# Layer norm, routed expert layers and linear attention over 4096 tokens

A Trainium2 kernel in raw Bass, and a series of changes to it. Each change is traced through the code, then its result is given.

The kernel normalises 4096 tokens in 8 blocks of 512, routes each token to two of eight experts, runs the expert layer, then linear attention, then a second expert pass. Each engine has one instruction stream: PE does products and transposes into PSUM banks, the scalar engine does activations and copies, Vector does statistics, splits and sums, Pool does powers, row scatters and gathers, and the sync engine issues bulk loads and stores. `x_tok` stays in SBUF as the running residual, and `xn_new`, `mv` and `rstdh` are single buffers reused by the 16 layer-norm turns listed in `LN_ORDER`. Semaphores that count upward order everything across engines, and each turn, step or block waits for its own count.

## The inputs

The reference program's inputs, by name, type and shape:

~~~text
L0_attn_x: float32 [4, 1024, 128]
L0_attn_Wq: float32 [128, 1024]
L0_attn_bq: float32 [1024]
L0_attn_Wk: float32 [128, 1024]
L0_attn_bk: float32 [1024]
L0_attn_Wv: float32 [128, 1024]
L0_attn_bv: float32 [1024]
L0_attn_Wo: float32 [1024, 128]
L0_attn_bo: float32 [128]
L0_ffn_gate_w: float32 [8, 128]
L0_ffn_expert_bias: float32 [8]
L0_ffn_w_up: float32 [8, 512, 128]
L0_ffn_w_down: float32 [8, 128, 512]
~~~

## The kernel

This version passes the check below. Parts that the changes do not touch are left out, as marked.

~~~python
from contextlib import ExitStack
import numpy as np
import concourse.bass as bass
from concourse import mybir
P = 128
B, T, D = 4, 1024, 128
NTOK = B * T
NTILE = NTOK // P
TPB = 4
BLK = TPB * P
NBLK = NTOK // BLK
E, I, TOPK = 8, 512, 2
CH = I // P
SLOTS, NPAIR, NTABLE = 24 * 2 * P, 23, 24
PAIR = 2
NP = CH // PAIR
NPB = E * NP
H, DH = 16, 64
HD = H * DH
NHP = HD // P
VZ = DH + 1
UPB = T // BLK
LN_EPS, GATE_EPS, DEN_EPS = 1e-5, 1e-6, 1e-6
# ... lines 24 to 26 left out
ALU = mybir.AluOpType
ACT = mybir.ActivationFunctionType
AX_X = mybir.AxisListType.X
RMAX = bass.bass_isa.ReduceOp.max
CORE = 2.0 ** -23
ONE = 2.0 ** 14
QKV_SCALE = 2.0 ** 9
FEATURE = 2.0 ** -14
BIAS_ONE = 2.0 ** 11
XSCALE = 4096.0
W_UP, W_DOWN, W_QKV, W_OUT = range(4)
def constants():
# ... lines 39 to 41 left out
    trig_rows = np.concatenate([np.tile(cos, (DH, 1)), np.tile(sin, (DH, 1))], 0)
# ... lines 43 to 46 left out
    slot_tile = np.tile((np.arange(NTABLE) * 2 * P).astype(f), (P, 1))
    keep = np.tile((np.arange(E * NTILE // 2) % (NTILE // 2) != 0).astype(f), (P, 1))
    digit = np.tile((8.0 ** (np.arange(NTABLE) % 8)).astype(f), (P, 1))
    below = (np.arange(P)[:, None] < np.arange(P)[None, :]).astype(f)
    return {
# ... lines 52 to 56 left out
        "c_rank": np.tile(np.arange(E, 0, -1, dtype=f), (P, 1)),
    }
def at_least(eng, sem, value):
    if isinstance(value, int) and value <= 0:
        return
    eng.wait_ge(sem, value)
def build(nc, d):
    with ExitStack() as ctx:
        def sb(name, shape, dt=F32):
            return ctx.enter_context(nc.sbuf_tensor(name, shape, dt))
        def sem(name):
            return ctx.enter_context(nc.semaphore(name))
# ... lines 69 to 125 left out
        rt_tile = sb("rt_tile", [P, NTABLE])
        slot_idx = sb("slot_idx", [P, 2, 2, NTILE // 2], U32)
        tile_e = sb("tile_e", [P, 2, 3], I32)
        rt_pack = sb("rt_pack", [P, 3])
        digit = sb("digit", [P, NTABLE])
        zt = sb("zt", [P, TPB, D])
        st6 = sb("st6", [P, TPB, 6])
        mv = sb("mv", [P, TPB, 2])
        var4 = sb("var4", [P, TPB])
        rstdh = sb("rstdh", [P, TPB])
        fmv = sb("fmv", [P, TPB, 2])
        fst6 = sb("fst6", [P, TPB, 6])
        fvar4 = sb("fvar4", [P, TPB])
        frstdh = sb("frstdh", [P, TPB])
        first_st6 = sb("first_st6", [P, NTILE, 6])
        first_mv = sb("first_mv", [P, NTILE, 2])
        first_var4 = sb("first_var4", [P, NTILE])
        first_rstdh = sb("first_rstdh", [P, NTILE])
        minus_half = sb("minus_half", [P, NTILE])
        xn_new = sb("xn_new", [P, TPB, D])
        xT32 = sb("xT32", [P, BLK])
        arena_a = sb("arena_a", [P, 4096])
        arena_b = sb("arena_b", [P, 4096])
        arena_c = sb("arena_c", [P, 7520])
        def carve(arena):
            at = [0]
            def take(n, dt=F32):
                words = n * mybir.dt.size(dt) // 4
                view = arena[:, at[0]:at[0] + words]
                at[0] += words
                assert at[0] <= arena.shape[1], at[0]
                return view if dt == F32 else view.bitcast(dt)
            return take
        take = carve(arena_c)
# ... lines 160 to 193 left out
        bank = [ctx.enter_context(nc.psum_tensor(f"bank{i}", [P, 2, BLK], F32)) for i in range(4)]
# ... lines 195 to 198 left out
        ps_tr = bank[3][:, 1, :]
        ps_so = bank[0]
        ps_st = bank[1]
        ps_pj = [bank[2][:, 0, :], bank[2][:, 1, :]]
        ps_op = bank[3][:, 0, :]
        in_x = [sem("in_x0"), sem("in_x1")]
        in_up, in_dn, in_att = sem("in_up"), sem("in_dn"), sem("in_att")
        in_const, in_tab = sem("in_const"), sem("in_tab")
        out_done = sem("out_done")
        zeroed = sem("zeroed")
        bias_zeroed = sem("bias_zeroed")
        const_ready = sem("const_ready")
        first_stats, first_mean, first_var, first_rstd, first_norm, first_tr, first_hi = (
            sem(f"first_{n}") for n in "stats mean var rstd norm tr hi".split())
        max_part, max_all = sem("max_part"), sem("max_all")
        scale_step = sem("scale_step")
        scale_ready = sem("scale_ready")
        split_hi = sem("split_hi")
        w_up_ready, w_dn_ready, w_att_ready = sem("w_up_ready"), sem("w_dn_ready"), sem("w_att_ready")
        arena_free = sem("arena_free")
        ln_read, ln_mean, ln_var, ln_rstd, ln_norm = (sem(f"ln_{n}") for n in "read mean var rstd norm".split())
        ln_tr, ln_hi, ln_lo = (sem(n) for n in ("ln_tr", "ln_hi", "ln_lo"))
        gate_mm, gate_read = sem("gate_mm"), sem("gate_read")
        gate_step, gate_exp, gate_in = sem("gate_step"), sem("gate_exp"), sem("gate_in")
        mask_ready, route_mm, route_step, route_read, route_done = (
            sem(n) for n in "mask_ready route_mm route_step route_read route_done".split())
        xhl_hi, xhl_lo = sem("xhl_hi"), sem("xhl_lo")
        xs_zero = [sem("xs_zero0"), sem("xs_zero1")]
# ... lines 227 to 238 left out
        def give(eng, *sems):
            for s in sems:
                eng.sem_inc(s, 1)
        def wait_apart(eng, sem, value):
            eng.wait_ge(sem, value)
            eng.sem_inc(passed, 1)
        block = ctx.enter_context(nc.Block())
        def blk_cols(n):
            return bass.ds(n * BLK, BLK)
        def tile_of(t3, n, t):
            return t3[:, bass.ds(n * TPB + t, 1), :].rearrange("p a d -> p (a d)")
        HALF = NTILE // 2
        TPI = 8
        def first_ln_stats(v, half):
            v.wait_ge(in_x[half], 16)
            for t in range(half * HALF, (half + 1) * HALF):
                i = nc.vector.bn_stats(first_st6[:, t, :], x_tok[:, t, :])
            i.then_inc(first_stats, 1)
            v.wait_ge(first_stats, half + 1)
            for t in range(half * HALF, (half + 1) * HALF):
                i = nc.vector.bn_aggr(first_mv[:, t, :], first_st6[:, t, :])
            i.then_inc(first_mean, 1)
            v.wait_ge(first_mean, half + 1)
            tiles = slice(half * HALF, (half + 1) * HALF)
            nc.vector.tensor_scalar(first_var4[:, tiles], first_mv[:, tiles, 1], LN_EPS, 4.0, ALU.add, ALU.mult
                                    ).then_inc(first_var, 1)
        def first_ln_power(g, half):
            g.wait_ge(first_var, half + 1)
            tiles = slice(half * HALF, (half + 1) * HALF)
            nc.gpsimd.tensor_tensor(first_rstdh[:, tiles], first_var4[:, tiles], minus_half[:, tiles], ALU.pow
                                    ).then_inc(first_rstd, 1)
        def first_ln_apply(v, half):
            v.wait_ge(first_rstd, half + 1)
            with v.Fori(half * HALF // TPI, (half + 1) * HALF // TPI) as i:
                for t in range(TPI):
                    tile = bass.ds(i * TPI + t, 1)
                    op = nc.vector.tensor_scalar(
                        xnh[:, tile, :].rearrange("p a d -> p (a d)"), x_tok[:, tile, :].rearrange("p a d -> p (a d)"),
                        first_mv[:, tile, 0:1].rearrange("p a s -> p (a s)"), first_rstdh[:, tile],
                        ALU.subtract, ALU.mult)
                    if t % TPB == TPB - 1:
                        op.then_inc(first_norm, 1)
        def first_transpose(pe):
            pe.wait_ge(in_const, 16 * len(small))
            for n in range(NBLK):
                pe.wait_ge(first_norm, n + 1)
                for t in range(TPB):
                    i = nc.tensor.transpose(ps_first[n][:, t * P:(t + 1) * P], xnh[:, n * TPB + t, :], ident[:])
                i.then_inc(first_tr, 1)
            for n in range(NBLK):
                pe.wait_ge(first_hi, n + 1)
                for t in range(TPB):
                    i = nc.tensor.matmul(ps_first[n][:, t * E:(t + 1) * E], first_xT32[n][:, t * P:(t + 1) * P],
                                         gate_sb[:], start=True, stop=True)
                i.then_inc(gate_mm, 1)
        def first_copy(act):
            for n in range(NBLK):
                act.wait_ge(first_tr, n + 1)
                nc.scalar.activation(first_xT32[n], ps_first[n], ACT.Copy, scale=XSCALE).then_inc(first_hi, 1)
        def first_logits(v):
            for n in range(NBLK):
                v.wait_ge(gate_mm, n + 1)
                read_logits(v, n, ps_first[n], 2.0 / XSCALE)
        def read_logits(v, n, ps, scale=2.0):
            nc.vector.scalar_tensor_tensor(
                logits[:, bass.ds(n * TPB, TPB), :], ps[:, 0:TPB * E].rearrange("p (t e) -> p t e", t=TPB), scale,
                gbias[:].unsqueeze(1).to_broadcast([P, TPB, E]), ALU.mult, ALU.add).then_inc(gate_read, 1)
        EARLY = NBLK // 2
        LN_ORDER = [(0, n) for n in range(EARLY)]
        for n in range(EARLY):
            LN_ORDER += [(1, n), (0, EARLY + n)]
        LN_ORDER += [(1, n) for n in range(EARLY, NBLK)]
        def turn(r, n):
            return LN_ORDER.index((r, n))
        def ln_stats(v, r, n):
            for t in range(TPB):
                i = nc.vector.bn_stats(st6[:, t, :], tile_of(x_tok, n, t))
            i.then_inc(ln_read, 1)
            v.wait_ge(ln_read, turn(r, n) + 1)
            for t in range(TPB):
                i = nc.vector.bn_aggr(mv[:, t, :], st6[:, t, :])
            i.then_inc(ln_mean, 1)
            v.wait_ge(ln_mean, turn(r, n) + 1)
            nc.vector.tensor_scalar(var4[:], mv[:, :, 1], LN_EPS, 4.0, ALU.add, ALU.mult).then_inc(ln_var, 1)
        def ln_power(g, r, n):
            g.wait_ge(ln_var, turn(r, n) + 1)
            nc.gpsimd.tensor_tensor(rstdh[:], var4[:], minus_half[:, 0:TPB], ALU.pow).then_inc(ln_rstd, 1)
        def ln_apply(v, r, n):
            v.wait_ge(ln_rstd, turn(r, n) + 1)
            v.wait_ge(ln_hi, turn(r, n) + 1)
            for t in range(TPB):
                i = nc.vector.tensor_scalar(xn_new[:, t, :], tile_of(x_tok, n, t), mv[:, t, 0:1], rstdh[:, t:t + 1],
                                            ALU.subtract, ALU.mult)
            i.then_inc(ln_norm, 1)
        def ln_transpose(pe, r, n):
            pe.wait_ge(ln_norm, turn(r, n) + 1)
            for t in range(TPB):
                i = nc.tensor.transpose(ps_tr[:, t * P:(t + 1) * P], xn_new[:, t, :], ident[:])
            i.then_inc(ln_tr, 1)
        def ln_copy(act, r, n):
            if turn(r, n):
                r_was, n_was = LN_ORDER[turn(r, n) - 1]
                if r_was:
                    act.wait_ge(gate_mm, NBLK + n_was + 1)
                else:
                    act.wait_ge(ln_lo, n_was + 2)
            act.wait_ge(ln_tr, turn(r, n) + 1)
            nc.scalar.activation(xT32[:], ps_tr, ACT.Copy)
            if r:
                half, at = divmod(n, NBLK // 2)
                nc.scalar.activation(xhl[:, half, at * TPB:(at + 1) * TPB, 0:D], xn_new[:], ACT.Copy, scale=XSCALE)
                nc.scalar.activation(xnh[:, n * TPB:(n + 1) * TPB, :], xn_new[:], ACT.Copy).then_inc(ln_hi, 1)
            else:
                nc.scalar.activation(xT_hi[:, blk_cols(n)], ps_tr, ACT.Copy, scale=XSCALE).then_inc(ln_hi, 1)
        def ln_low(v, n):
            v.wait_ge(ln_hi, turn(0, n) + 2)
            nc.vector.scalar_tensor_tensor(xT_lo[:, blk_cols(n)], xT32[:], XSCALE, xT_hi[:, blk_cols(n)],
                                           ALU.mult, ALU.subtract).then_inc(ln_lo, 1)
        def ln_split(v, n):
            half, at = divmod(n, NBLK // 2)
            tiles = slice(at * TPB, (at + 1) * TPB)
            v.wait_ge(ln_hi, turn(1, n) + 2)
            nc.vector.scalar_tensor_tensor(xhl[:, half, tiles, D:2 * D], xn_new[:], XSCALE, xhl[:, half, tiles, 0:D],
                                           ALU.mult, ALU.subtract).then_inc(xhl_lo, 1)
        def gate_product(pe, n):
            pe.wait_ge(ln_hi, turn(1, n) + 2)
            for t in range(TPB):
                i = nc.tensor.matmul(ps_tr[:, t * E:(t + 1) * E], xT32[:, t * P:(t + 1) * P], gate_sb[:],
                                     start=True, stop=True)
            i.then_inc(gate_mm, 1)
        def gate_logits(v, r, n):
            v.wait_ge(gate_mm, r * NBLK + n + 1)
            read_logits(v, n, ps_tr)
        GATE_BEFORE = (0, 1, 3, 5, 7, 9, 11, 13, 15, 17)
        GATE_STEPS = 19
        GATE_PIECES = 10
# ... lines 375 to 379 left out
            def then(ins):
                ins.then_inc(gate_step, 1)
                step[0] += 1
                v.wait_ge(gate_step, step[0])
            def col(c):
                return gcol[:, c, tiles]
            def wide(c):
                return col(c).unsqueeze(2).to_broadcast([P, HALF, E])
# ... lines 388 to 424 left out
        def gating_exp(act, i):
            tiles = slice((i % 2) * HALF, (i % 2 + 1) * HALF)
            act.wait_ge(gate_in, i + 1)
            nc.scalar.activation(gw[:, tiles, :], gt[:, tiles, :], ACT.Exp).then_inc(gate_exp, 1)
        def route_product(pe, i):
            pe.wait_ge(mask_ready, i + 1)
            if i:
                pe.wait_ge(route_read, i)
            mask = rt_mask[:].rearrange("p e t -> p (e t)")
            nc.tensor.matmul(ps_tr[:, 0:P], below_b[:], mask, start=True, stop=True)
            nc.tensor.matmul(ps_tr[:, P:2 * P], ones_b[:], mask, start=True, stop=True).then_inc(route_mm, 1)
        ROUTE_STEPS = 16
        def route(v, i):
# ... lines 438 to 440 left out
            def then(ins):
                ins.then_inc(route_step, 1)
                step[0] += 1
                v.wait_ge(route_step, step[0])
            def flat(t3):
                return t3[:].rearrange("p e t -> p (e t)")
# ... lines 447 to 449 left out
            nc.vector.tensor_scalar(rt_int[:], rt_incl[:, :, HALF - 1], float(2 * P - 1), None, ALU.add)
            nc.vector.tensor_tensor(flat(rt_base), flat(rt_incl), ps_tr[:, 0:P], ALU.add).then_inc(route_read, 1)
            v.wait_ge(route_read, i + 1)
            nc.vector.tensor_tensor(flat(rt_base), flat(rt_base), flat(rt_tot), ALU.subtract)
# ... lines 454 to 472 left out
        def stored(g, slot):
            return 16 * len([x for x in range(g) if x % 3 == slot])
        def split_high(act, i):
            half = i % 2
            act.wait_ge(first_norm, (NBLK // 2) * (half + 1))
            nc.scalar.activation(xhl[:, half, :, 0:D], xnh[:, half * HALF:(half + 1) * HALF, :], ACT.Copy, scale=XSCALE
                                 ).then_inc(xhl_hi, 1)
        def split_low(v, i):
            half = i % 2
            v.wait_ge(xhl_hi, i + 1)
            nc.vector.scalar_tensor_tensor(xhl[:, half, :, D:2 * D], xnh[:, half * HALF:(half + 1) * HALF, :], XSCALE,
                                           xhl[:, half, :, 0:D], ALU.mult, ALU.subtract).then_inc(xhl_lo, 1)
        def scatter(g, i, tiles):
            half, k = i % 2, i // 2
            if tiles[0] == 0:
                g.wait_ge(xhl_lo, (1, 2, 2 + NBLK // 2, 2 + NBLK)[i])
                g.wait_ge(route_done, i + 1)
                if k == 0:
                    g.wait_ge(xs_zero[half], 16)
            for t in tiles:
                for choice in range(2):
                    nc.gpsimd.indirect_dma_start(
                        d["xs"][half], bass.IndirectOffsetOnAxis(slot_idx[:, half, choice, t:t + 1], axis=0),
                        xhl[:, half, t, :], None).then_inc(scat[half], 16)
        def add_input(g, i):
            tiles = slice((i % 2) * HALF, (i % 2 + 1) * HALF)
            nc.gpsimd.tensor_tensor(x_tok[:, tiles, :], x_tok[:, tiles, :], xnh[:, tiles, :], ALU.add
                                    ).then_inc(f["x_sum"], 1)
        def rows_of(q):
            if EARLY <= q < NBLK:
                late = xhl[:, 1, :, :].rearrange("p (b t) f -> p b (t f)", b=2)[:, q % 2, :].bitcast(F32)
                return late.rearrange("p (t s f) -> p t s f", t=TPB, s=2)
            return yg[q % 2]
        def gather(g, q, parts=range(2 * TPB)):
            i, half = q // 4, (q // 4) % 2
            if 0 in parts:
                if q % 4 == 0:
                    for slot in range(3):
                        g.wait_ge(out_ys[slot], stored(NPAIR * (i + 1), slot))
                if q > 1:
                    g.wait_ge(f["comb_done"], q - 1)
            for part in parts:
                t, choice = divmod(part, 2)
                at = (q % 4) * TPB + t
                nc.gpsimd.indirect_dma_start(
                    rows_of(q)[:, t, choice, :], None, d["ys"][half],
                    bass.IndirectOffsetOnAxis(slot_idx[:, half, choice, at:at + 1], axis=0)).then_inc(gath[q % 2], 16)
        def finish_power(g, q):
            g.wait_ge(f["fin_var"], q + 1)
            nc.gpsimd.tensor_tensor(frstdh[:], fvar4[:], minus_half[:, 0:TPB], ALU.pow).then_inc(f["fin_rstd"], 1)
        def combine(v, q):
            tile0 = (q % 8) * TPB
# ... lines 525 to 542 left out
                i = nc.vector.bn_aggr(fmv[:, t, :], fst6[:, t, :])
            i.then_inc(f["fin_ag"], 1)
            v.wait_ge(f["fin_ag"], q + 1)
            nc.vector.tensor_scalar(fvar4[:], fmv[:, :, 1], LN_EPS, 4.0, ALU.add, ALU.mult).then_inc(f["fin_var"], 1)
        def finish_apply(v, q):
            tiles = slice((q % 8) * TPB, (q % 8 + 1) * TPB)
            v.wait_ge(f["fin_rstd"], q + 1)
            for t in range(TPB):
                i = nc.vector.tensor_scalar(zt[:, t, :], zt[:, t, :], fmv[:, t, 0:1], frstdh[:, t:t + 1],
                                            ALU.subtract, ALU.mult)
            i.then_inc(f["fin_z"], 1)
            v.wait_ge(f["fin_z"], q + 1)
            v.wait_ge(f["x_sum"], q // 4 + 1)
            nc.vector.tensor_tensor(x_tok[:, tiles, :], x_tok[:, tiles, :], zt[:], ALU.add).then_inc(f["fin_x"], 1)
        def spread(p, lag):
            return p >= lag and (p - lag) % 4 == 0 and (p - lag) // 4 < NBLK // 2
        PAIRS_AND_MORE = NPAIR + 8
        def ffn_pe(pe, k):
            def turn_in(G):
                pe.wait_ge(in_xs[G % 3], 16 * (G // 3 + 1))
                if G:
                    pe.wait_ge(f["x_copied"], G)
                for part in range(2):
                    for s in range(2):
                        at = (2 * part + s) * P
                        i = nc.tensor.transpose(ps_x[:, at:at + P], xs_in[G % 3][:, s, part * D:(part + 1) * D], ident_h[:])
                i.then_inc(f["x_tr"], 1)
            def expert_at(packs, p):
                at = ((packs[p // 8] >> (3 * (p % 8))) & 7) * I
                return nc.s_assert_within(at, 0, (E - 1) * I, skip_runtime_bounds_check_because="three bits")
# ... lines 573 to 604 left out
            for i in (2 * k, 2 * k + 1):
# ... lines 606 to 609 left out
                for p in range(PAIRS_AND_MORE if i % 2 else NPAIR + 2):
                    G = NPAIR * i + p
# ... lines 612 to 629 left out
        def ffn_act(act, k):
            for i in (2 * k, 2 * k + 1):
                for p in range(PAIRS_AND_MORE if i % 2 else NPAIR):
                    G = NPAIR * i + p
                    if p < NPAIR:
                        act.wait_ge(f["up_done"], G + 1)
                        if G > 1:
                            act.wait_ge(f["lo_done"], G - 1)
                        nc.scalar.activation(h32[G % 2], ps_pre[G % 2][:, :, :].rearrange("p c t -> p (c t)"), ACT.Gelu,
                                             scale=s_pre[:, 0:1]).then_inc(f["gelu_done"], 1)
                        act.wait_ge(f["gelu_done"], G + 1)
                        if G > 3:
                            act.wait_ge(f["down_done"], G - 3)
                        nc.scalar.activation(h_hi[G % 4], h32[G % 2], ACT.Copy, scale=s_h[:, 0:1]
                                             ).then_inc(f["hi_act"], 1)
                    if k == 0 and i % 2 and spread(p, 14):
                        ln_copy(act, 0, (p - 14) // 4)
                    if k and i % 2 == 0:
                        if p == 2:
                            ln_copy(act, 1, NBLK - 1)
                        if p == 4:
                            gating_exp(act, 3)
        def ffn_dve(v, k):
            def copy_in(G):
                v.wait_ge(f["x_tr"], G + 1)
                if G > 1:
                    v.wait_ge(f["up_done"], G - 1)
                nc.vector.tensor_copy(xs_T[G % 2], ps_x).then_inc(f["x_copied"], 1)
            def low(G):
                v.wait_ge(f["hi_act"], G + 1)
                nc.vector.scalar_tensor_tensor(h_lo[G % 4], h32[G % 2], s_h[:, 0:1], h_hi[G % 4], ALU.mult, ALU.subtract
                                               ).then_inc(f["lo_done"], 1)
            def take_y(G):
                v.wait_ge(f["down_done"], G + 1)
                if G > 2:
                    v.wait_ge(out_ys[G % 3], 16 * (G // 3))
                nc.vector.tensor_copy(y_sb[G % 3].rearrange("p s f -> p (s f)"), ps_y[G % 2]).then_inc(f["y_used"], 1)
            for i in (2 * k, 2 * k + 1):
                copy_in(NPAIR * i)
                copy_in(NPAIR * i + 1)
                for p in range(PAIRS_AND_MORE if i % 2 else NPAIR + 2):
# ... lines 671 to 700 left out
                    if i % 2 and k == 0 and spread(p, 12):
                        ln_apply(v, 0, (p - 12) // 4)
                    if i % 2 and k == 0 and spread(p, 15):
                        ln_low(v, (p - 15) // 4)
            if k:
# ... lines 706 to 708 left out
        def ffn_pool(g, k):
            def finishing(q, power, norm):
                gather(g, q)
                if power is not None:
                    finish_power(g, power)
                if k == 0 and norm is not None:
                    ln_power(g, 0, norm % 8)
            if k == 0:
                scatter(g, 0, range(0, 10))
                reduce_largest(g, 2, 9, 2)
                scatter(g, 0, range(10, HALF))
                scatter(g, 1, range(0, HALF))
                add_input(g, 0)
                add_input(g, 1)
            else:
                ln_power(g, 1, NBLK - 1)
                add_input(g, 2)
                scatter(g, 3, range(0, HALF))
                add_input(g, 3)
            q = 8 * k
            finishing(q, None, None)
            finishing(q + 1, q, None)
            finishing(q + 2, q + 1, q)
            finishing(q + 3, q + 2, q + 1)
            for b in (2, 3):
                if b == 3:
                    finish_power(g, q + 3)
                if k == 0:
                    ln_power(g, 0, b)
            if k:
                finishing(q + 4, None, None)
                finishing(q + 5, q + 4, None)
                finishing(q + 6, q + 5, None)
                finishing(q + 7, q + 6, None)
                finish_power(g, q + 7)
        def ffn_sync(sp, k):
            def load(G):
                i, p = divmod(G, NPAIR)
                if p == 0:
                    sp.wait_ge(scat[i % 2], 16 * 2 * HALF * (k + 1))
                    if i == 2:
                        sp.wait_ge(a["sc_done"], NHP * NBLK)
# ... lines 751 to 755 left out
            def store(G):
                i, p = divmod(G, NPAIR)
                sp.wait_ge(f["y_used"], G + 1)
                rows = d["ys"][i % 2][2 * P * p:2 * P * (p + 1), :]
                sp.dma_start(rows.rearrange("(s p) f -> p s f", p=P), y_sb[G % 3]).then_inc(out_ys[G % 3], 16)
# ... lines 761 to 773 left out
            if k:
                rows = d["out"].rearrange("(t p) d -> p t d", p=P)
                for n in range(NBLK):
                    sp.wait_ge(f["fin_x"], 8 + n + 1)
                    tiles = slice(n * TPB, (n + 1) * TPB)
                    sp.dma_start(rows[:, tiles, :], x_tok[:, tiles, :]).then_inc(out_done, 16)
        def last_step(n):
            return NHP * n + NHP - 1
        def run_of(u, hp):
            return s_run[:, bass.ds(u, 1), hp, :].rearrange("p u f -> p (u f)")
        def three(dst, lhs, rhs, first, last):
            nc.tensor.matmul(dst, lhs[0], rhs[0], start=first, stop=False, skip_group_check=True)
            nc.tensor.matmul(dst, lhs[0], rhs[1], start=False, stop=False, skip_group_check=True)
            return nc.tensor.matmul(dst, lhs[1], rhs[0], start=False, stop=last, skip_group_check=True)
# ... lines 788 to 814 left out
        def rest_of_v(pe, hp, s):
            pe.wait_ge(a["v_hi_done"], s + 1)
            nc.tensor.matmul(ps_pj[(5 * hp + 4) % 2].rearrange("p (c f) -> p c f", f=DH), minus_i[:], v_hi[:, :, 0:DH],
                             start=False, stop=True, skip_group_check=True).then_inc(a["v_rest"], 1)
        def attention_pe(pe):
# ... lines 820 to 825 left out
            def transpose_out(s):
                pe.wait_ge(a["o32_done"], s + 2)
                for c in range(TPB):
                    i = nc.tensor.transpose(ps_tr[:, c * P:(c + 1) * P],
                                            o32[:, c, :, :].rearrange("p h f -> p (h f)"), ident[:])
                i.then_inc(a["otr_done"], 1)
            def project_out(hp, s):
                pe.wait_ge(a["ot_lo_done"], s + 1)
                for c in range(TPB):
                    o_t = tuple(oT[:, part * BLK + c * P:part * BLK + (c + 1) * P] for part in range(2))
                    i = three(ps_op[:, c * P:(c + 1) * P], o_t, (wo_hi[:, hp, :], wo_lo[:, hp, :]),
                              hp == 0 and c == 0, hp == NHP - 1 and c == TPB - 1)
                i.then_inc(a["op_done"], 1)
            def step_body(n, hp):
# ... lines 840 to 864 left out
                if hp:
                    if hp == 5 and n:
                        pe.wait_ge(ln_hi, turn(1, n - 1) + 2)
                    if hp == 6:
                        pe.wait_ge(gate_read, NBLK + n)
                    transpose_out(s - 1)
                else:
                    if n > 0:
                        if 1 < n <= EARLY + 1:
                            pe.wait_ge(ln_hi, turn(0, EARLY + n - 2) + 2)
                        if n == 6:
                            pe.wait_ge(route_read, 3)
# ... lines 877 to 934 left out
        def attention_act(act):
            def relu_q(hp, s, js):
                act.wait_ge(a["q_trig_done"], s)
                for j in js:
# ... lines 939 to 941 left out
                    nc.scalar.activation(dst, ps_pj[(5 * hp + j) % 2], ACT.Relu, bias=bias, scale=FEATURE
                                         ).then_inc(a["q_evac"], 1)
            def high(dst, src, ready, value, done, scale=1.0):
                act.wait_ge(ready, value)
                nc.scalar.activation(dst, src, ACT.Copy, scale=scale).then_inc(done, 1)
            def k_high(s):
                high(k_hi, k_trig, a["k_trig_done"], s + 1, a["k_hi_done"])
            def v_high(hp, s):
                high(v_hi[:, :, 0:DH], ps_pj[(5 * hp + 4) % 2].rearrange("p (c f) -> p c f", f=DH),
                     a["pv_done"], s + 1, a["v_hi_done"], FEATURE)
            def v_low(hp, s):
                act.wait_ge(a["v_rest"], s + 1)
                nc.scalar.activation(v_lo[:, :, 0:DH], ps_pj[(5 * hp + 4) % 2].rearrange("p (c f) -> p c f", f=DH), ACT.Copy,
                                     scale=FEATURE).then_inc(a["v_lo_done"], 1)
            def q_high(s):
                high(q_hi, arena_a[:, 0:2 * BLK], a["q_trig_done"], s + 1, a["q_hi_done"])
            def copy_out(s):
                act.wait_ge(a["otr_done"], s + 1)
                nc.scalar.activation(oT[:, 0:BLK], ps_tr, ACT.Copy).then_inc(a["ot_copied"], 1)
            def ahead(n, hp, do):
                if hp < NHP - 1:
                    do(hp + 1)
                else:
                    if n < NBLK - 1:
                        do(0)
# ... lines 967 to 974 left out
            for b in range(B):
                for u in range(UPB):
                    n = b * UPB + u
                    for hp in range(NHP):
# ... lines 979 to 985 left out
                        nc.scalar.activation(s_hi[:, 0:2 * VZ], run_of(u, hp), ACT.Copy)
                        nc.scalar.activation(s_hi[:, 2 * VZ:], s_pref, ACT.Copy).then_inc(a["s_hi_done"], 1)
                        ahead(n, hp, lambda to: relu_q(to, s + 1, (2,)))
                        if hp:
# ... lines 990 to 1016 left out
            def k_low(s):
                v.wait_ge(a["k_hi_done"], s + 1)
                nc.vector.tensor_tensor(k_lo, k_trig, k_hi, ALU.subtract).then_inc(a["k_lo_done"], 1)
            def out_low(s):
                v.wait_ge(a["ot_copied"], s + 1)
                nc.vector.tensor_tensor(oT[:, BLK:2 * BLK], ps_tr, oT[:, 0:BLK], ALU.subtract
                                        ).then_inc(a["ot_lo_done"], 1)
            def ahead(n, u, hp, do):
                if hp < NHP - 1:
                    do(u, hp + 1)
                else:
                    if n < NBLK - 1:
                        do(1 - u, 0)
# ... lines 1030 to 1114 left out
        def add_attention(v, n):
            x = x_tok[:, bass.ds(n * TPB, TPB), :].rearrange("p t d -> p (t d)")
            v.wait_ge(a["op_done"], NHP * n + NHP)
            nc.vector.scalar_tensor_tensor(x, ps_op, s_att[:, 0:1], x, ALU.mult, ALU.add).then_inc(a["att_sum"], 1)
        def attention_pool(g):
            def trig_q(u, s):
                at_least(g, a["q_lo_done"], s)
                wait_apart(g, a["q_evac"], 3 * s + 2)
                for h in range(2):
                    i = nc.gpsimd.tensor_tensor(q_trig[h], q_relu[h], trig_rows[:, bass.ds(u * BLK, BLK)], ALU.mult)
                i.then_inc(a["q_trig_done"], 1)
            def add_bias(p):
                wait_apart(g, a["att_sum"], p + 2)
                x = x_tok[:, bass.ds(p * TPB, TPB), :]
                nc.gpsimd.tensor_tensor(x, x, bo_row[:].unsqueeze(1).to_broadcast([P, TPB, D]), ALU.add
                                        ).then_inc(a["att_x"], 1)
            g.wait_ge(in_tab, 16 * TABLES)
            trig_q(0, 0)
            for b in range(B):
                for u in range(UPB):
                    n = b * UPB + u
                    for hp in range(NHP):
                        s = NHP * n + hp
                        g.wait_ge(a["q_hi_done"], s + 1)
                        nc.gpsimd.tensor_tensor(q_lo, arena_a[:, 0:2 * BLK], q_hi, ALU.subtract
                                                ).then_inc(a["q_lo_done"], 1)
                        g.wait_ge(a["s_hi_done"], s + 1)
                        nc.gpsimd.tensor_tensor(s_lo[:, 0:2 * VZ], run_of(u, hp), s_hi[:, 0:2 * VZ], ALU.subtract)
                        nc.gpsimd.tensor_tensor(s_lo[:, 2 * VZ:], s_pref, s_hi[:, 2 * VZ:], ALU.subtract
                                                ).then_inc(a["s_lo_done"], 1)
                        if hp < NHP - 1:
                            trig_q(u, s + 1)
                        else:
                            if n < NBLK - 1:
                                trig_q(1 - u, s + 1)
                        if hp == 0:
                            if n > 0:
                                add_bias(n - 1)
                        if hp == 1:
                            if n > 0:
                                ln_power(g, 1, n - 1)
                        if n < EARLY:
                            gather(g, EARLY + n, (hp,))
                        if 0 < n <= EARLY and hp == 1:
                            finish_power(g, EARLY + n - 1)
                        if 0 < n <= EARLY and hp == 4:
                            ln_power(g, 0, EARLY + n - 1)
                        at = 8 * (n - 6) + hp - 1
                        if at >= 0:
                            scatter(g, 2, (at + 1,) if at else (0, 1))
            add_bias(NBLK - 1)
        TINY = float(2.0 ** -99)
        def largest_of(v, col, src, last=False):
            i = nc.vector.tensor_reduce(largest[:, col:col + 1], src, AX_X, ALU.max, apply_absolute_value=True)
            if last:
                i.then_inc(max_part, 1)
        def reduce_largest(g, c0, c1, k):
            g.wait_ge(max_part, k + 1)
            nc.gpsimd.partition_all_reduce(largest_all[:, c0:c1], largest[:, c0:c1], P, RMAX).then_inc(max_all, 1)
        chain = [0]
        def link(v, ins):
            ins.then_inc(scale_step, 1)
            chain[0] += 1
            v.wait_ge(scale_step, chain[0])
        def power_of_two(v, col, src):
            at = slice(col, col + 1)
            link(v, nc.vector.tensor_scalar(s_tmp[:, 0:1], src, TINY, None, ALU.max))
            link(v, nc.vector.tensor_scalar(pow2[:, at].bitcast(I32), s_tmp[:, 0:1].bitcast(I32), 0x7F800000, None,
                                            ALU.bitwise_and))
            link(v, nc.vector.reciprocal(rpow2[:, at], pow2[:, at]))
            link(v, nc.vector.tensor_scalar(s_w[:, at], rpow2[:, at], QKV_SCALE if col == W_QKV else 2.0 ** 14, None,
                                            ALU.mult))
        flat_dn_hi, flat_dn_lo = (w[:].rearrange("p c d -> p (c d)") for w in (wdn_hi, wdn_lo))
        def scale_up(v):
            v.wait_ge(max_all, 1)
            power_of_two(v, W_UP, largest_all[:, 0:1])
            link(v, nc.vector.tensor_scalar(s_pre[:], pow2[:, W_UP:W_UP + 1], 2.0 ** -25, None, ALU.mult))
            nc.vector.tensor_scalar(s_h[:], rpow2[:, W_UP:W_UP + 1], 2.0 ** 7, None, ALU.mult).then_inc(scale_ready, 1)
        def scale_down(v):
            v.wait_ge(max_all, 2)
            power_of_two(v, W_DOWN, largest_all[:, 1:2])
            link(v, nc.vector.tensor_scalar(s_tmp[:, 1:2], pow2[:, W_DOWN:W_DOWN + 1], 2.0 ** -21, None, ALU.mult))
            nc.vector.tensor_tensor(s_y[:], s_tmp[:, 1:2], pow2[:, W_UP:W_UP + 1], ALU.mult).then_inc(scale_ready, 1)
        def expert_weights_high(act, k):
            hi, raw, col = ((wup_hi[:], arena_a[:], W_UP), (flat_dn_hi, arena_b[:], W_DOWN))[k]
            act.wait_ge(scale_ready, k + 1)
            nc.scalar.activation(hi, raw, ACT.Copy, scale=s_w[:, col:col + 1]).then_inc(split_hi, 1)
        def expert_weights_low(v, col):
            hi, lo, raw, ready = ((wup_hi[:], wup_lo[:], arena_a[:], w_up_ready),
                                  (flat_dn_hi, flat_dn_lo, arena_b[:], w_dn_ready))[col]
            v.wait_ge(split_hi, col + 1)
            nc.vector.scalar_tensor_tensor(lo, raw, s_w[:, col:col + 1], hi, ALU.mult, ALU.subtract).then_inc(ready, 1)
        ATT_SETUP_SLOTS = ((0, 0), (0, 2), (0, 4), (0, 6), (0, 10), (0, 12), (0, 14),
                           (1, 0), (1, 6), (1, 8), (1, 10), (1, 12))
        LINKS, LINKS_BEFORE = 10, (0, 0, 0, 0, 0, 16, 17, 18, 19, 20, 22, 28, 33)
        def attention_weights(v, j):
            chain[0] = LINKS + LINKS_BEFORE[j]
            raw = [arena_a[:, i * HD:(i + 1) * HD] for i in range(4)]
            s_qkvw, s_outw = s_w[:, W_QKV:W_QKV + 1], s_w[:, W_OUT:W_OUT + 1]
            def both(hi, lo, src, scale):
                link(v, nc.vector.tensor_scalar(hi, src, scale, None, ALU.mult))
                return nc.vector.scalar_tensor_tensor(lo, src, scale, hi, ALU.mult, ALU.subtract)
# ... lines 1217 to 1264 left out
        TABLES = len(tables)
        def clear(sp, half):
            rows = d["xs"][half].rearrange("(p t a) f -> p t (a f)", p=P, a=4)
            sp.dma_start(rows, zeros.unsqueeze(1).to_broadcast([P, SLOTS // (4 * P), 8 * P])).then_inc(xs_zero[half], 16)
        @block.sync
        def _(sp):
            x = d["x"].rearrange("(t p) d -> p t d", p=P)
            for half in range(2):
                tiles = slice(half * HALF, (half + 1) * HALF)
                sp.dma_start(x_tok[:, tiles, :], x[:, tiles, :]).then_inc(in_x[half], 16)
            sp.dma_start(arena_a[:], d["w_up"]).then_inc(in_up, 16)
            sp.dma_start(arena_b[:], d["w_down"]).then_inc(in_dn, 16)
# ... lines 1277 to 1287 left out
        @block.scalar
        def _(act):
            for dst, src in small:
                act.dma_start(dst, src).then_inc(in_const, 16)
            give(act, ln_hi)
            first_copy(act)
            split_high(act, 0)
            split_high(act, 1)
            gating_exp(act, 0)
            expert_weights_high(act, W_UP)
            gating_exp(act, 1)
            expert_weights_high(act, W_DOWN)
            ffn_act(act, 0)
            attention_act(act)
            ffn_act(act, 1)
        @block.gpsimd
        def _(g):
            give(g, a["s_lo_done"])
            nc.gpsimd.memset(minus_half[:], -0.5)
            nc.gpsimd.memset(bias_one[:], 0.0).then_inc(bias_zeroed, 1)
            g.wait_ge(bias_zeroed, 1)
            nc.gpsimd.memset(bias_one[0:2, :], BIAS_ONE)
            nc.gpsimd.memset(ones_b[:], 1.0)
            nc.gpsimd.memset(ones8[:], 1.0).then_inc(zeroed, 1)
            nc.gpsimd.memset(zeros, 0.0).then_inc(zeroed, 1)
            g.wait_ge(zeroed, 2)
            first_ln_power(g, 0)
            first_ln_power(g, 1)
            reduce_largest(g, 0, 1, 0)
            reduce_largest(g, 1, 2, 1)
            ffn_pool(g, 0)
            attention_pool(g)
            ffn_pool(g, 1)
        @block.vector
        def _(v):
            give(v, ln_lo, a["s_ready"], a["o32_done"], a["att_sum"])
            first_ln_stats(v, 0)
            first_ln_stats(v, 1)
            first_ln_apply(v, 0)
            first_ln_apply(v, 1)
            v.wait_ge(in_up, 16)
# ... lines 1329 to 1339 left out
            nc.vector.tensor_copy(below_b[:], route_raw[:, at + E * NTILE // 2:at + E * NTILE // 2 + P])
            nc.vector.tensor_copy(digit[:], route_raw[:, at + E * NTILE // 2 + P:]).then_inc(const_ready, 1)
            v.wait_ge(const_ready, 1)
            first_logits(v)
# ... lines 1344 to 1357 left out
        def _(pe):
            first_transpose(pe)
            pe.wait_ge(const_ready, 1)
            pe.wait_ge(gate_read, NBLK)
            ffn_pe(pe, 0)
            attention_pe(pe)
            ffn_pe(pe, 1)
_ORDER = ("x", "wq", "wk", "wv", "wo", "bq2", "bkT", "bk", "bv", "bo", "gate_w", "gbias", "w_up", "w_down")
def kernel(L0_attn_x, L0_attn_Wq, L0_attn_bq, L0_attn_Wk, L0_attn_bk, L0_attn_Wv, L0_attn_bv, L0_attn_Wo, L0_attn_bo,
# ... lines 1367 to 1386 left out
    d = {n: nc.dram_tensor(f"in_{n}", v.shape, mybir.dt.from_np(v.dtype), kind="ExternalInput").ap()
         for n, v in arrays.items()}
    d["xs"] = [nc.dram_tensor(f"xs{i}", (SLOTS, 2 * D), F16, kind="Internal").ap() for i in range(2)]
    d["ys"] = [nc.dram_tensor(f"ys{i}", (NPAIR * 2 * P, D), F32, kind="Internal").ap() for i in range(2)]
    d["out"] = nc.dram_tensor("out_x", (NTOK, D), F32, kind="ExternalOutput").ap()
# ... lines 1392 to 1395 left out
~~~

## The check

Each version is built for the chip and then run in the instruction-level simulator with its race detector on. The run must end, and the outputs must be finite and agree with the reference within bounds. A version can fail by a data race (a PSUM bank conflict among them), a semaphore race, a deadlock, NaN or inf, wrong values, a read of memory that it has not written, or a refusal by the build. The simulator fills memory that was never written with NaN and refuses most reads of bytes that still belong to an earlier tile.

## Change 1, to the kernel above

This one passes the check and is taken as given; a later change starts from it.

~~~diff
--- before.py
+++ after.py
@@ -208,8 +208,8 @@
         zeroed = sem("zeroed")
         bias_zeroed = sem("bias_zeroed")
         const_ready = sem("const_ready")
-        first_stats, first_mean, first_var, first_rstd, first_norm, first_tr, first_hi = (
-            sem(f"first_{n}") for n in "stats mean var rstd norm tr hi".split())
+        first_stats, first_mean, first_var, first_rstd, first_norm, first_tr, first_hi, first_line = (
+            sem(f"first_{n}") for n in "stats mean var rstd norm tr hi line".split())
         max_part, max_all = sem("max_part"), sem("max_all")
         scale_step = sem("scale_step")
         scale_ready = sem("scale_ready")
~~~

## Change 2, on top of change 1

This one passes the check and is taken as given; later changes start from it.

~~~diff
--- before.py
+++ after.py
@@ -141,6 +141,7 @@
         first_mv = sb("first_mv", [P, NTILE, 2])
         first_var4 = sb("first_var4", [P, NTILE])
         first_rstdh = sb("first_rstdh", [P, NTILE])
+        first_gain, first_shift = sb("first_gain", [P, NTILE]), sb("first_shift", [P, NTILE])
         minus_half = sb("minus_half", [P, NTILE])
         xn_new = sb("xn_new", [P, TPB, D])
         xT32 = sb("xT32", [P, BLK])
@@ -267,6 +268,22 @@
             tiles = slice(half * HALF, (half + 1) * HALF)
             nc.gpsimd.tensor_tensor(first_rstdh[:, tiles], first_var4[:, tiles], minus_half[:, tiles], ALU.pow
                                     ).then_inc(first_rstd, 1)
+        def first_ln_line(g, half):
+            g.wait_ge(first_rstd, half + 1)
+            tiles = slice(half * HALF, (half + 1) * HALF)
+            nc.gpsimd.tensor_scalar(first_gain[:, tiles], first_rstdh[:, tiles], 1.0, None, ALU.add)
+            nc.gpsimd.tensor_scalar(first_shift[:, tiles], first_rstdh[:, tiles], -1.0, None, ALU.mult
+                                    ).then_inc(first_line, 1)
+            g.wait_ge(first_line, 2 * half + 1)
+            nc.gpsimd.tensor_tensor(first_shift[:, tiles], first_shift[:, tiles], first_mv[:, tiles, 0], ALU.mult
+                                    ).then_inc(first_line, 1)
+        def first_sum(act, half):
+            act.wait_ge(first_line, 2 * half + 2)
+            act.wait_ge(first_norm, (NBLK // 2) * (half + 1))
+            for t in range(half * HALF, (half + 1) * HALF):
+                i = nc.scalar.activation(x_tok[:, t, :], x_tok[:, t, :], ACT.Identity, bias=first_shift[:, t:t + 1],
+                                         scale=first_gain[:, t:t + 1])
+            i.then_inc(f["x_sum"], 1)
         def first_ln_apply(v, half):
             v.wait_ge(first_rstd, half + 1)
             with v.Fori(half * HALF // TPI, (half + 1) * HALF // TPI) as i:
@@ -326,6 +343,8 @@
         def ln_apply(v, r, n):
             v.wait_ge(ln_rstd, turn(r, n) + 1)
             v.wait_ge(ln_hi, turn(r, n) + 1)
+            if turn(r, n) and LN_ORDER[turn(r, n) - 1][0]:
+                v.wait_ge(f["x_sum"], 2 + LN_ORDER[turn(r, n) - 1][1] + 1)
             for t in range(TPB):
                 i = nc.vector.tensor_scalar(xn_new[:, t, :], tile_of(x_tok, n, t), mv[:, t, 0:1], rstdh[:, t:t + 1],
                                             ALU.subtract, ALU.mult)
@@ -346,8 +365,8 @@
             nc.scalar.activation(xT32[:], ps_tr, ACT.Copy)
             if r:
                 half, at = divmod(n, NBLK // 2)
-                nc.scalar.activation(xhl[:, half, at * TPB:(at + 1) * TPB, 0:D], xn_new[:], ACT.Copy, scale=XSCALE)
-                nc.scalar.activation(xnh[:, n * TPB:(n + 1) * TPB, :], xn_new[:], ACT.Copy).then_inc(ln_hi, 1)
+                nc.scalar.activation(xhl[:, half, at * TPB:(at + 1) * TPB, 0:D], xn_new[:], ACT.Copy, scale=XSCALE
+                                     ).then_inc(ln_hi, 1)
             else:
                 nc.scalar.activation(xT_hi[:, blk_cols(n)], ps_tr, ACT.Copy, scale=XSCALE).then_inc(ln_hi, 1)
         def ln_low(v, n):
@@ -494,10 +513,10 @@
                     nc.gpsimd.indirect_dma_start(
                         d["xs"][half], bass.IndirectOffsetOnAxis(slot_idx[:, half, choice, t:t + 1], axis=0),
                         xhl[:, half, t, :], None).then_inc(scat[half], 16)
-        def add_input(g, i):
-            tiles = slice((i % 2) * HALF, (i % 2 + 1) * HALF)
-            nc.gpsimd.tensor_tensor(x_tok[:, tiles, :], x_tok[:, tiles, :], xnh[:, tiles, :], ALU.add
-                                    ).then_inc(f["x_sum"], 1)
+        def add_input(g, n):
+            g.wait_ge(ln_norm, turn(1, n) + 1)
+            x = x_tok[:, n * TPB:(n + 1) * TPB, :]
+            nc.gpsimd.tensor_tensor(x, x, xn_new[:], ALU.add).then_inc(f["x_sum"], 1)
         def rows_of(q):
             if EARLY <= q < NBLK:
                 late = xhl[:, 1, :, :].rearrange("p (b t) f -> p b (t f)", b=2)[:, q % 2, :].bitcast(F32)
@@ -552,7 +571,7 @@
                                             ALU.subtract, ALU.mult)
             i.then_inc(f["fin_z"], 1)
             v.wait_ge(f["fin_z"], q + 1)
-            v.wait_ge(f["x_sum"], q // 4 + 1)
+            v.wait_ge(f["x_sum"], q // 4 + 1 if q < NBLK else q - NBLK + 3)
             nc.vector.tensor_tensor(x_tok[:, tiles, :], x_tok[:, tiles, :], zt[:], ALU.add).then_inc(f["fin_x"], 1)
         def spread(p, lag):
             return p >= lag and (p - lag) % 4 == 0 and (p - lag) // 4 < NBLK // 2
@@ -718,13 +737,10 @@
                 reduce_largest(g, 2, 9, 2)
                 scatter(g, 0, range(10, HALF))
                 scatter(g, 1, range(0, HALF))
-                add_input(g, 0)
-                add_input(g, 1)
             else:
                 ln_power(g, 1, NBLK - 1)
-                add_input(g, 2)
+                add_input(g, NBLK - 1)
                 scatter(g, 3, range(0, HALF))
-                add_input(g, 3)
             q = 8 * k
             finishing(q, None, None)
             finishing(q + 1, q, None)
@@ -1153,6 +1169,9 @@
                         if hp == 1:
                             if n > 0:
                                 ln_power(g, 1, n - 1)
+                        if hp == 3:
+                            if n > 0:
+                                add_input(g, n - 1)
                         if n < EARLY:
                             gather(g, EARLY + n, (hp,))
                         if 0 < n <= EARLY and hp == 1:
@@ -1297,6 +1316,8 @@
             expert_weights_high(act, W_UP)
             gating_exp(act, 1)
             expert_weights_high(act, W_DOWN)
+            first_sum(act, 0)
+            first_sum(act, 1)
             ffn_act(act, 0)
             attention_act(act)
             ffn_act(act, 1)
@@ -1313,6 +1334,8 @@
             g.wait_ge(zeroed, 2)
             first_ln_power(g, 0)
             first_ln_power(g, 1)
+            first_ln_line(g, 0)
+            first_ln_line(g, 1)
             reduce_largest(g, 0, 1, 0)
             reduce_largest(g, 1, 2, 1)
             ffn_pool(g, 0)
~~~

## Change 3, on top of change 2

~~~diff
--- before.py
+++ after.py
@@ -737,10 +737,13 @@
                 reduce_largest(g, 2, 9, 2)
                 scatter(g, 0, range(10, HALF))
                 scatter(g, 1, range(0, HALF))
+                add_input(g, 0)
+                add_input(g, 1)
             else:
                 ln_power(g, 1, NBLK - 1)
-                add_input(g, NBLK - 1)
+                add_input(g, 2)
                 scatter(g, 3, range(0, HALF))
+                add_input(g, 3)
             q = 8 * k
             finishing(q, None, None)
             finishing(q + 1, q, None)
~~~

The change puts `add_input` calls with arguments 0 and 1 into the first `ffn_pool` pass, and replaces the second pass's `NBLK - 1` call by calls with 2 and 3. Two things are to be checked: whether `ln_norm` can reach the count `add_input` awaits while Pool stands at each call, and whether every block of `x_tok` receives its own `xn_new` exactly once.

In `ffn_pool(g, 0)` the call `add_input(g, 0)` follows `scatter(g, 1, range(0, HALF))` and opens with `g.wait_ge(ln_norm, turn(1, n) + 1)`. (1, 0) is turn 4, so the wait is for 5. `ln_norm` rises by one in each `ln_apply`, and each of those first waits for `ln_rstd` at its turn plus 1. Turn 0's `ln_power` is inside `finishing(q + 2, q + 1, q)`, behind the new call. Turn 4's is `ln_power(g, 1, n - 1)` at n = 1 in `attention_pool`, further behind.

Pool therefore holds at `ln_norm` 5, `ln_rstd` stays at 0, and the first `ln_apply` cannot pass its wait, so `ln_norm` stays at 0. The gathers of `finishing(q, None, None)` are also behind the call, so Vector gets no expert rows to combine. The circle is closed.

The blocks are wrong too: `attention_pool` still adds 0 to 6, so 0 to 3 would be added twice and 7 never. Pool stops in the first pass, before that can show.

Verdict: it deadlocks.

Result: the version deadlocked.

~~~text
DeadlockException: Deadlock detected!
simulate(): machine quiescent with 27 timeline(s) still parked — deadlock:
  core 0 I-11877: parked on DeviceAcquire { device: Engine { engine: PE, component: WAIT_STAGE }, role: OTHER, parts: DeviceParts { mask: 65535, mode: 0 } }
  core 0 I-11877: parked on SemWait { wait: SyncWait { sync_type: semaphore, id: 161, ant_name: Some("x_copied"), wait_mode: sem_ge_imm, wait_value: Some(33), wait_reg: None }, receive_overhead_ns: 29 }
  core 0 I-11878: parked on DeviceAcquire { device: Engine { engine: PE, component: WAIT_STAGE }, role: OTHER, parts: DeviceParts { mask: 65535, mode: 0 } }
  core 0 I-11879: parked on DeviceAcquire { device: Engine { engine: PE, component: WAIT_STAGE }, role: OTHER, parts: DeviceParts { mask: 65535, mode: 0 } }
[cut]
~~~

## Change 4, on top of change 2

~~~diff
--- before.py
+++ after.py
@@ -343,8 +343,6 @@
         def ln_apply(v, r, n):
             v.wait_ge(ln_rstd, turn(r, n) + 1)
             v.wait_ge(ln_hi, turn(r, n) + 1)
-            if turn(r, n) and LN_ORDER[turn(r, n) - 1][0]:
-                v.wait_ge(f["x_sum"], 2 + LN_ORDER[turn(r, n) - 1][1] + 1)
             for t in range(TPB):
                 i = nc.vector.tensor_scalar(xn_new[:, t, :], tile_of(x_tok, n, t), mv[:, t, 0:1], rstdh[:, t:t + 1],
                                             ALU.subtract, ALU.mult)
~~~

The change removes from `ln_apply` the wait on `x_sum` that followed a second-round turn in `LN_ORDER`. Two things are to be checked: whether the `ln_rstd` wait alone places each rewrite of `xn_new` after the preceding `add_input` has read it, and whether Pool issues that `add_input` ahead of the next turn's `ln_power` at every such turn, those in the second `ffn_pool` pass included.

`ln_apply` still opens with `v.wait_ge(ln_rstd, turn(r, n) + 1)`, and the turn's own `ln_power` on Pool raises that count. The GPSIMD page of the Trainium skill says that a core starts the next instruction when it has finished its share of the present one, and that an instruction completes when all eight cores are done. A completed `ln_power` thus means every core has finished its share of any earlier `add_input`, reads of `xn_new` included.

`add_input(g, n - 1)` stands at `hp == 3`. After (1, 0) to (1, 3) come (0, 4) to (0, 7), whose `ln_power(g, 0, EARLY + n - 1)` stands at `hp == 4` of the same n, 1 to 4. Adds 4 and 5 stand in n = 5 and 6, and the next powers at `hp == 1` of n = 6 and 7. Add 6, in n = 7, precedes `ln_power(g, 1, NBLK - 1)`, which heads the second pass. Add 7 follows turn 15, the last, so all seven rewrites come after their reader.

Verdict: it passes the check.

Result: the version passed the check.

## Change 5, on top of change 2

~~~diff
--- before.py
+++ after.py
@@ -571,7 +571,7 @@
                                             ALU.subtract, ALU.mult)
             i.then_inc(f["fin_z"], 1)
             v.wait_ge(f["fin_z"], q + 1)
-            v.wait_ge(f["x_sum"], q // 4 + 1 if q < NBLK else q - NBLK + 3)
+            v.wait_ge(f["x_sum"], q // 4 + 1)
             nc.vector.tensor_tensor(x_tok[:, tiles, :], x_tok[:, tiles, :], zt[:], ALU.add).then_inc(f["fin_x"], 1)
         def spread(p, lag):
             return p >= lag and (p - lag) % 4 == 0 and (p - lag) // 4 < NBLK // 2
~~~

The change makes `finish_apply` wait for `x_sum` at `q // 4 + 1` in both rounds, in place of a per-block count in the second. Two things are to be checked: whether every second-round `finish_apply` is ordered after the `add_input` that writes the same block of `x_tok`, by `fin_rstd` if not by `x_sum`, and whether the first round's counts still cover the half that `first_sum` writes.

In the second round q runs from 8 to 15, so the wait is now for 3 or 4, while block q - 8 is summed when `x_sum` reaches q - 5, up to 10. The count alone no longer names the block. `finish_apply` also opens with `v.wait_ge(f["fin_rstd"], q + 1)`, raised by `finish_power(g, q)`. The earliest of these for q = 8 is in `finishing(q + 1, q, None)` of the second `ffn_pool`, behind `add_input(g, NBLK - 1)`. Adds 0 to 6 are earlier still, in `attention_pool`.

The Trainium skill's GPSIMD page has each core finish its share of one instruction before starting the next, and completion waits for all eight cores. `fin_rstd` at 9 therefore follows every add, and so do the later counts.

For q below 8 the expression is the same: 1 for q 0 to 3 and 2 for q 4 to 7. `first_sum(act, 0)` writes tiles 0 to 15, blocks 0 to 3, and makes the count 1; `first_sum(act, 1)` writes blocks 4 to 7 and makes it 2. Both rounds stay ordered.

Verdict: it passes the check.

Result: the version passed the check.
